# A change to a kernel

A Trainium2 kernel in raw Bass. Each change is traced through the code before it is run; then its result is given, and at the end why.

## The inputs

From the reference program:

~~~python
kernel_name = 'mk_seq_preln_d4_jaxref_r8_a78c78'
~~~

The reference program's inputs, by name, type and shape:

~~~text
L0_attn_x: float32 [16, 256, 128]
L0_attn_Wq: float32 [128, 1024]
L0_attn_Wk: float32 [128, 1024]
L0_attn_Wv: float32 [128, 1024]
L0_attn_Wg: float32 [128, 1024]
L0_attn_Wo: float32 [1024, 128]
L0_attn_w1: float32 [128, 342]
L0_attn_w2: float32 [128, 342]
L0_attn_w3: float32 [342, 128]
L0_attn_g_attn: float32 [128]
L0_attn_g_ffn: float32 [128]
L0_ffn_weight: float32 [128, 128]
L0_ffn_bias: float32 [128]
L1_attn_Wq: float32 [128, 128]
L1_attn_bq: float32 [128]
L1_attn_Wk: float32 [128, 128]
L1_attn_bk: float32 [128]
L1_attn_Wv: float32 [128, 128]
L1_attn_bv: float32 [128]
L1_attn_Wo: float32 [128, 128]
L1_attn_bo: float32 [128]
L1_ffn_wg: float32 [128, 8]
L1_ffn_w1: float32 [8, 128, 512]
L1_ffn_b1: float32 [8, 512]
L1_ffn_w2: float32 [8, 512, 128]
L1_ffn_b2: float32 [8, 128]
L2_attn_Wq: float32 [128, 128]
L2_attn_Wk: float32 [128, 128]
L2_attn_Wv: float32 [128, 128]
L2_attn_Wo: float32 [128, 128]
L2_ffn_ln1_g: float32 [128]
L2_ffn_ln1_b: float32 [128]
L2_ffn_w1: float32 [512, 128]
L2_ffn_b1: float32 [512]
L2_ffn_ln2_g: float32 [512]
L2_ffn_ln2_b: float32 [512]
L2_ffn_w2: float32 [128, 512]
L2_ffn_b2: float32 [128]
L3_attn_ln_gamma: float32 [128]
L3_attn_ln_beta: float32 [128]
L3_attn_W_in: float32 [128, 512]
L3_attn_b_in: float32 [512]
L3_attn_conv_w: float32 [4, 256]
L3_attn_conv_b: float32 [256]
L3_attn_W_x: float32 [256, 96]
L3_attn_W_dt: float32 [64, 256]
L3_attn_b_dt: float32 [256]
L3_attn_A_log: float32 [256, 16]
L3_attn_D: float32 [256]
L3_attn_W_out: float32 [256, 128]
L3_attn_b_out: float32 [128]
L3_ffn_router_w: float32 [128, 8]
L3_ffn_router_b: float32 [8]
L3_ffn_w1: float32 [8, 128, 512]
L3_ffn_b1: float32 [8, 512]
L3_ffn_w2: float32 [8, 512, 128]
L3_ffn_b2: float32 [8, 128]
L3_ffn_ln_g: float32 [128]
L3_ffn_ln_b: float32 [128]
~~~

## The kernel

This version passes the check below. Parts that the changes do not touch are left out, as marked.

~~~python
from contextlib import ExitStack
import concourse.bass as bass
import numpy as np
from concourse import mybir
F32 = mybir.dt.float32
BF16 = mybir.dt.bfloat16
I32 = mybir.dt.int32
U32 = mybir.dt.uint32
ALU = mybir.AluOpType
ACT = mybir.ActivationFunctionType
AXX = mybir.AxisListType.X
ds = bass.ds
P = 128
SEQ = 256
NSEQ = 16
NTILE = NSEQ * SEQ // P
# ... lines 17 to 21 left out
def wait_apart(eng, g, sem, value):
# ... lines 23 to 25 left out
    if eng is g.pool:
        eng.tensor_tensor(scrap, g.ones[:, 0:1], g.ones[:, 0:1], ALU.mult)
# ... lines 28 to 52 left out
def constants():
    c = {}
    t = np.arange(P)
# ... lines 56 to 58 left out
    same = (t // blk) == (u // blk)
    mid = np.where(same & (loc_t >= half) & (loc_u >= half) & (u <= t), 1.0, 0.0)
    mid -= np.where(same & (loc_t < half) & (loc_u < half) & (u > t), 1.0, 0.0)
    upto = np.where(u <= t, 1.0, 0.0)
    def from_to(a, b):
        return np.where((t.T >= a) & (t.T < b), 1.0, 0.0).reshape(P, 1)
    both = [from_to(half, blk), from_to(blk, blk + half)]
    first = both + [from_to(half, P), from_to(blk + half, P)]
    second = both + [from_to(0, half), from_to(0, blk + half)]
    c["gate_sums"] = np.stack([np.concatenate([mid] + ends, 1) for ends in (first, second)], 1)
# ... lines 69 to 74 stand in the diff
    spare = np.zeros((E_N * CAP1, ROW), np.int32)
    spare[:, P] = RESULTS + np.arange(E_N * CAP1)
    c["spare_rows"] = spare.view(np.float32)
    c["expert_order"] = np.broadcast_to(8.0 - np.arange(8), (P, 8))
    freq = np.exp(np.arange(0, 8, 2, dtype=np.float32) * np.float32(-np.log(10000.0) / 8))
    ang = (np.arange(SEQ, dtype=np.float32)[:, None] * freq).T
    rope = np.zeros((HD, RH, SEQ), np.float32)
    rope[0::2], rope[1::2] = np.cos(ang)[:, None, :], -np.sin(ang)[:, None, :]
    c["rope"] = rope.reshape(P, SEQ)
    c["max_rows"] = np.where((u % 64 < 24) & (u % 8 == np.arange(8)), 1.0, 0.0)
    r = u - DR
    c["part_sum"] = np.where((r >= 0) & (r < 3 * NS) & (r % NS == np.arange(NS)), 1.0, 0.0)
    c["part_signs"] = np.concatenate([np.where((r >= n * NS) & (r < 3 * NS), -1.0, 0.0) for n in (1, 2)], 1)
    own = np.where(t <= u, 0.0, -3e38)
    c["causal"] = np.concatenate([own, np.zeros((P, P)), own], 1)
    return {k: np.ascontiguousarray(v if v.dtype == np.int32 else v.astype(np.float32)) for k, v in c.items()}
# ... lines 91 to 94 left out
def load(nc, g):
    g.loaded = nc.alloc_semaphore("loaded")
    sig = Signals(nc, "load")
    sb = Space(nc, "load")
# ... lines 99 to 102 left out
    with nc.Block() as block:
# ... lines 104 to 108 left out
        def _(pool):
            pool.memset(g.ident[:, :], 0.0).then_inc(made, 1)
            pool.memset(g.neg_half[:, :], -0.5)
            pool.memset(g.ones[:, :], 1.0)
            pool.memset(g.zeros[:, :], 0.0)
            pool.wait_ge(made, 1)
            pool.affine_select(out=g.ident[:, :], in_=g.ident[:, :], compare_op=ALU.not_equal, fill=1.0,
# ... lines 116 to 126 left out
class Norm:
    def __init__(self, g, sb, sig, eps2=None):
# ... lines 129 to 134 left out
    def vector(self, dve):
# ... lines 136 to 139 left out
        if self.eps2 is None:
# ... lines 141 to 149 left out
    def gpsimd(self, pool):
# ... lines 151 to 153 left out
        if self.eps2 is not None:
# ... lines 155 to 162 left out
    def __init__(self, g, sb, sig, n=2):
# ... lines 164 to 179 left out
def gla(nc, g):
    sb, sig = Space(nc, "gla"), Signals(nc, "gla")
    pb = g.pb
    QK, PREP, EX, SC, OB = (pb[0], pb[2]), (pb[1], pb[7]), pb[3], pb[4:6], pb[6]
    R = range(2)
# ... lines 185 to 234 left out
        before = ORDER[i]
# ... lines 236 to 242 left out
    def pe_item(pe, s, k, item):
# ... lines 244 to 250 left out
        if kind == "h":
            pe.wait_ge(hn_ready, s + 1)
            for t in range(2):
                ins = pe.transpose(PB[:, t * P:(t + 1) * P], hn[:, t, :], g.ident[:, :])
# ... lines 255 to 279 left out
    def act_item(act, s, k, item):
# ... lines 281 to 290 left out
        if kind == "k" or kind == "q":
            psum, done, summed = (k_psum, ksq_ready, kss_ready) if kind == "k" else (q_psum, qsq_ready, qss_ready)
# ... lines 293 to 297 left out
            act.activation(sq[:, :], PB[:, :], ACT.Square).then_inc(done, 1)
# ... lines 299 to 304 left out
    def dve_item(dve, s, k, item):
# ... lines 306 to 315 left out
        if kind == "k" or kind == "q":
            done, summed = (ksq_ready, kss_ready) if kind == "k" else (qsq_ready, qss_ready)
            dve.wait_ge(done, s * 4 + (c + 1))
            dve.tensor_reduce(ss[:, int(kind == "k"), c // 2, (c % 2) * 8:(c % 2 + 1) * 8],
                              sq[:, :].rearrange("p (h d) -> p h d", d=DK), AXX, ALU.add).then_inc(summed, 1)
        if kind == "v":
# ... lines 322 to 324 left out
            dve.tensor_tensor(chunk_out(vs[k], c).rearrange("p (h d) -> p h d", d=DK),
                              PB[:, :].rearrange("p (h d) -> p h d", d=DK),
                              rnk[:, c // 2, (c % 2) * 8:(c % 2 + 1) * 8].unsqueeze(2).broadcast_to([P, 8, DK]),
# ... lines 328 to 404 left out
    def dve_factors(dve, s, hp):
# ... lines 406 to 409 left out
        def factor(t, col, n):
            return e[:, t, P + col:P + col + n].unsqueeze(2).broadcast_to([P, n, 64])
        def of_tiles(col):
            return e[:, :, P + col:P + col + 1].broadcast_to([P, 2, 64])
# ... lines 414 to 422 left out
    def dve_seen(dve, s, hp):
        b = hp % 2
        wait_apart(dve, g, s_psum, at(s, hp))
        for hd in range(2):
            dve.copy_predicated(sT[b][:, hd, 0:2 * P], g.seen[:, :], SC[hd][:, 0:2 * P]).then_inc(sc_ready, 1)
# ... lines 428 to 432 left out
    def turns(eng, start, body, end):
        for step in range(HP):
            start(eng, step)
        body(eng, 0, 0, 1)
        with eng.Fori(0, NSEQ // 2 - 1) as i:
# ... lines 438 to 475 left out
    with nc.Block() as block:
# ... lines 477 to 482 left out
        def _(dve):
# ... lines 484 to 486 left out
            dve.tensor_copy(identb[:, :], g.ident[:, :])
            dve.tensor_tensor(heads[:, :], g.ident[:, 0:16], g.ident[:, 16:32], ALU.add).then_inc(headed, 1)
            dve.wait_ge(headed, 1)
            dve.tensor_tensor(heads[:, :], heads[:, :], g.ident[:, 32:48], ALU.add).then_inc(headed, 1)
            dve.wait_ge(headed, 2)
            dve.tensor_copy(sel[:, :, :], heads[:, :].unsqueeze(2).broadcast_to([P, HEADS, DK]))
            for b in R:
                for t in (sT[b],):
                    flat = t[tuple([slice(None)] * len(t.shape))]
                    ins = dve.memset(flat, 0.0)
# ... lines 497 to 504 left out
        def _(pool):
# ... lines 506 to 512 left out
            def scales(s):
                for j, out, summed, bounded, done in ((1, rnk[:, :, :], kss_ready, kmax_ready, rnk_ready),
# ... lines 515 to 518 left out
                    pool.tensor_tensor(out, ss[:, j, :, :], halves(g.neg_half[:, 0:2 * HEADS]), ALU.pow)\
                        .then_inc(done, 1)
# ... lines 521 to 531 left out
            nothing = halves(g.zeros[:, 0:2 * HEADS])
            with pool.Fori(0, NSEQ // 2) as i:
# ... lines 534 to 551 left out
def swiglu(nc, g):
    sb, sig = Space(nc, "ffn"), Signals(nc, "ffn")
# ... lines 554 to 574 left out
    with nc.Block() as block:
# ... lines 576 to 581 left out
        def _(dve):
# ... lines 583 to 633 left out
            with dve.Fori(0, NSEQ // 2 - 1) as i:
# ... lines 635 to 640 left out
        def _(pool):
            with pool.Fori(0, NSEQ // 2) as i:
# ... lines 643 to 647 left out
        def _(act):
# ... lines 649 to 666 left out
            with act.Fori(0, NSEQ // 2 - 1) as i:
# ... lines 668 to 670 left out
        def _(pe):
            pe.wait_ge(prep, 2)
            def tokens(i):
                for u in U:
# ... lines 675 to 677 left out
                    for h in range(2):
                        ins = pe.transpose(T[u][:, h * P:(h + 1) * P], hn[u][:, h, :], g.ident[:, :])
# ... lines 680 to 702 left out
            with pe.Fori(1, NSEQ // 2 - 1) as i:
# ... lines 704 to 713 left out
    def step(self, f, apart=None):
        for u in self.items:
            if self.n:
                if apart:
                    wait_apart(self.eng, apart, self.sems[u], self.i * self.per + self.n)
                else:
                    self.eng.wait_ge(self.sems[u], self.i * self.per + self.n)
            f(u).then_inc(self.sems[u], 1)
        self.n += 1
# ... lines 723 to 726 left out
        ins = dve.tensor_scalar(out[:, h, :], g.x[:, ds(s * (2 * P) + h * P, P)], mean_of(g, s * 2 + h),
                                scale_of(scale, s * 2 + h), ALU.subtract, ALU.mult)
    return ins
MX_STEPS = 12
def mx_quantise(chain, x, y, amax, sc, z, r, t, n):
# ... lines 732 to 735 left out
    def wide(ap):
        return ap.unsqueeze(2).broadcast_to([P, n, 32])
    chain.step(lambda u: dve.tensor_reduce(amax[u][:, :], blocks(x[u]), AXX, ALU.max, apply_absolute_value=True))
    chain.step(lambda u: dve.tensor_scalar(sc[u][:, :], amax[u][:, :], float(np.float32(1 / 7.5)) / 8, 1e-30 / 8,
# ... lines 740 to 754 left out
    def ties(u):
        for k in range(3):
            ins = dve.tensor_scalar(t[u][:, k, 0:w], z[u][:, k, 0:w], 0.5 * 2 ** k, float(2 ** k), ALU.is_ge, ALU.mult)
# ... lines 758 to 764 left out
def mx_linear(nc, g):
    sb, sig = Space(nc, "mx"), Signals(nc, "mx")
# ... lines 767 to 783 left out
    with nc.Block() as block:
        @block.vector
        def _(dve):
# ... lines 787 to 793 left out
            flat = [xn[u][:, :, :].rearrange("p a b -> p (a b)") for u in U]
            def quantised(i):
# ... lines 796 to 800 left out
                mx_quantise(ch, flat, y, amax, sc, z, r, t, 8)()
# ... lines 802 to 811 left out
            with dve.Fori(0, NSEQ // 2 - 1) as i:
# ... lines 813 to 819 left out
        def _(act):
            with act.Fori(0, NSEQ // 2) as i:
# ... lines 822 to 825 left out
        def _(pe):
            pe.wait_ge(wq_steps, MX_STEPS + 2)
            pe.transpose(T[0][:, 0:P], g.mx_w[:, :], g.ident[:, :]).then_inc(wT_psum, 1)
            pe.wait_ge(wT_ready, 1)
            def product(i):
                for u in U:
                    pe.wait_ge(steps[u], i * (MX_STEPS + 3) + MX_STEPS + 3)
                    for h in range(2):
                        ins = pe.transpose(T[u][:, h * P:(h + 1) * P], xn[u][:, h, :], g.ident[:, :])
                    ins.then_inc(xT_psum[u], 1)
                for u in U:
# ... lines 837 to 839 left out
                    for h in range(2):
                        o = O[u][:, h * P:(h + 1) * P]
                        pe.matmul(o, xT[u][:, h * P:(h + 1) * P], wT[:, :], start=True, stop=False)
                        ins = pe.matmul(o, g.ones[0:1, :], g.mx_b[:, :], start=False, stop=True)
                    ins.then_inc(o_psum[u], 1)
            product(0)
            with pe.Fori(1, NSEQ // 2) as i:
# ... lines 847 to 849 left out
def causal_attention(nc, g):
    sb, sig = Space(nc, "ca"), Signals(nc, "ca")
# ... lines 852 to 854 left out
    QS = float(P) ** -0.5
# ... lines 856 to 874 left out
    with nc.Block() as block:
        @block.vector
        def _(dve):
# ... lines 878 to 884 left out
            def attended(i, more=True):
# ... lines 886 to 892 left out
                for u in U:
                    dve.wait_ge(sm_ready[u], i + 1)
                    dve.tensor_reduce(mx[u][:, 0:1], sm[u][:, 0:P], AXX, ALU.max)
                    dve.tensor_reduce(mx[u][:, 1:2], sm[u][:, P:3 * P], AXX, ALU.max).then_inc(mx_ready[u], 1)
# ... lines 897 to 923 left out
            with dve.Fori(0, NSEQ // 2 - 1) as i:
# ... lines 925 to 930 left out
        def _(act):
# ... lines 932 to 936 left out
            def attended(i, more=True):
# ... lines 938 to 942 left out
                for u in U:
                    act.wait_ge(nmx_ready[u], i + 1)
                    act.activation(sm[u][:, 0:P], sm[u][:, 0:P], ACT.Exp, bias=mx[u][:, 0:1],
                                   accum_out=sums[u][:, 0:1])
                    act.activation(sm[u][:, P:3 * P], sm[u][:, P:3 * P], ACT.Exp, bias=mx[u][:, 1:2],
                                   accum_out=sums[u][:, 1:2]).then_inc(p_ready[u], 1)
# ... lines 949 to 954 left out
            with act.Fori(0, NSEQ // 2 - 1) as i:
# ... lines 956 to 958 left out
        def _(pe):
            def tokens(i):
                for u in U:
                    pe.wait_ge(xn_ready[u], i + 1)
                    for h in range(2):
                        ins = pe.transpose(B[u][3][:, h * P:(h + 1) * P], xn[u][:, h, :], g.ident[:, :])
                    ins.then_inc(xT_psum[u], 1)
            def attended(i, more=True):
                for u in U:
# ... lines 968 to 973 left out
                    for h in range(2):
                        o = B[u][2][:, h * P:(h + 1) * P]
                        pe.matmul(o, xT[u][:, h * P:(h + 1) * P], g.l1_Wv[:, :], start=True, stop=False)
                        ins = pe.matmul(o, g.ones[0:1, :], g.l1_bv[:, :], start=False, stop=True)
# ... lines 978 to 983 left out
                for u in U:
                    pe.wait_ge(p_ready[u], i + 1)
                    for j in range(3):
                        ins = pe.transpose(B[u][0][:, j * P:(j + 1) * P], sm[u][:, j * P:(j + 1) * P], g.ident[:, :])
# ... lines 988 to 1005 left out
            with pe.Fori(1, NSEQ // 2 - 1) as i:
                attended(i)
            attended(NSEQ // 2 - 1, False)
    sb.close()
    sig.close()
E_N, HID = 8, 512
HC = HID // P
GT = 4
NGROUP = NTILE // GT
TOKENS = NTILE * P
CAP1 = 2 * ((TOKENS + E_N - 1) // E_N)
# ... lines 1017 to 1022 stand in the diff
    norm = Norm(g, sb, sig)
    xn = [sb(f"xn{u}", [P, 2, P]) for u in U]
    xT = [sb(f"xT{u}", [P, SEQ]) for u in U]
    rows = [g.xT[:, :], sb("rows", [P, NTILE * ROW])[:, :]]
    lg = sb("lg", [P, NTILE * E_N])
    xn_ready, xT_psum, xT_ready, kept0, kept1, lg_psum, lg_ready = (
        sig("xn", 2), sig("xTp", 2), sig("xT", 2), sig("kept0", 2), sig("kept1", 2), sig("lgp", 2), sig("lg", 2))
    T = [g.pb[2 * u] for u in U]
    L = [g.pb[2 * u + 1] for u in U]
    a3 = [sb(f"a{k}", [P, NTILE, E_N]) for k in range(8)]
    b2 = [sb(f"b{k}", [P, NTILE]) for k in range(6)]
    total = sb("total", [P, 3, NTILE * E_N])
    done, exp_ready, oh_ready, cum_psum, cum_ready = sig("done"), sig("exp"), sig("oh"), sig("cump"), sig("cum")
# ... lines 1036 to 1051 stand in the diff
        return ap[:, :].unsqueeze(2).broadcast_to([P, NTILE, E_N])
    def per_expert(ap):
        return ap.unsqueeze(1).broadcast_to([P, NTILE, E_N])
    def row_ids(k):
        return rows[k].rearrange("p (t c) -> p t c", c=ROW)[:, :, P].bitcast(I32)
    with nc.Block() as block:
        @block.vector
        def _(dve):
            norm.vector(dve)
            for k in range(2):
                dve.tensor_copy(row_ids(k), g.ids[:, k, :])
            def logits(i):
# ... lines 1064 to 1068 left out
                for u in U:
                    dve.wait_ge(lg_psum[u], i + 1)
                    dve.tensor_copy(lg[:, ds(i * (4 * E_N) + u * 2 * E_N, 2 * E_N)], L[u][:, 0:2 * E_N])\
                        .then_inc(lg_ready[u], 1)
            logits(0)
            with dve.Fori(1, NSEQ // 2) as i:
                logits(i)
            n = [0]
            def step(ins):
                n[0] += 1
                ins.then_inc(done, 1)
                dve.wait_ge(done, n[0])
            for u in U:
                dve.wait_ge(lg_ready[u], NSEQ // 2)
            lg3 = lg[:, :].rearrange("p (t e) -> p t e", e=E_N)
            pr, oh1, oh2, tmp, val, hit, over, even = a3
            m, s1, p1, p2, w1, w2 = b2
            step(dve.tensor_reduce(m[:, :], lg3, AXX, ALU.max))
            step(dve.tensor_tensor(pr[:, :, :], lg3, per_tile(m), ALU.subtract))
            dve.tensor_scalar(base[:, :], g.expert_order[:, :], -float(cap), 8.0 * cap - 1.0, ALU.mult, ALU.add)
            dve.tensor_scalar(spare[:, :, :], g.ids[:, :, :], float(E_N * cap), None, ALU.add)
            dve.wait_ge(exp_ready, 1)
            step(dve.tensor_reduce(s1[:, :], pr[:, :, :], AXX, ALU.add))
            step(dve.reciprocal(s1[:, :], s1[:, :]))
            step(dve.tensor_tensor(pr[:, :, :], pr[:, :, :], per_tile(s1), ALU.mult))
            for oh, top in ((oh1, p1), (oh2, p2)):
                step(dve.tensor_reduce(top[:, :], pr[:, :, :], AXX, ALU.max))
                step(dve.tensor_tensor(tmp[:, :, :], pr[:, :, :], per_tile(top), ALU.is_equal))
                step(dve.tensor_tensor(tmp[:, :, :], tmp[:, :, :], per_expert(g.expert_order[:, :]), ALU.mult))
                step(dve.tensor_reduce(m[:, :], tmp[:, :, :], AXX, ALU.max))
                step(dve.tensor_tensor(oh[:, :, :], tmp[:, :, :], per_tile(m), ALU.is_equal))
                if oh is oh1:
                    step(dve.scalar_tensor_tensor(out=pr[:, :, :], in0=oh[:, :, :], scalar=-2.0, in1=pr[:, :, :],
                                                  op0=ALU.mult, op1=ALU.add))
            step(dve.tensor_tensor(m[:, :], p1[:, :], p2[:, :], ALU.add))
            step(dve.reciprocal(m[:, :], m[:, :]))
            step(dve.tensor_tensor(w1[:, :], p1[:, :], m[:, :], ALU.mult))
            step(dve.tensor_tensor(w2[:, :], p2[:, :], m[:, :], ALU.mult))
# ... lines 1107 to 1140 stand in the diff
            else:
                dve.tensor_copy(hit[:, :, :], oh1[:, :, :]).then_inc(oh_ready, 1)
            def queued(k, oh, wk, chosen, place):
                step(dve.tensor_tensor(chosen, chosen, oh[:, :, :], ALU.mult))
                step(dve.tensor_tensor(place, place, per_expert(base[:, :]), ALU.add))
                step(dve.tensor_tensor(place, place, chosen, ALU.mult))
                step(dve.tensor_reduce(ok[:, :], chosen, AXX, ALU.add))
                step(dve.tensor_reduce(m[:, :], place, AXX, ALU.add))
                step(dve.tensor_tensor(g.gate[:, k, :], wk[:, :], ok[:, :], ALU.mult))
                step(dve.tensor_scalar(ok[:, :], ok[:, :], -1.0, 1.0, ALU.mult, ALU.add))
# ... lines 1151 to 1153 left out
            for k in range(2):
                dve.wait_ge(cum_psum, k + 1)
                step(dve.tensor_copy(total[:, 0, :], tot_bank[:, 0:256]))
                step(dve.tensor_copy(total[:, 2, :], cum_bank[:, 0:256]))
                tv = total[:, :, :].rearrange("p k (t e) -> p k t e", e=E_N)
                for e in range(E_N):
                    ins = dve.tensor_tensor_scan(tv[:, 1, :, e], tv[:, 0, :, e], g.zeros[:, 0:NTILE], 0.0,
                                                 ALU.add, ALU.add)
                step(ins)
                step(dve.tensor_copy(small[1 + k][:, :], tv[:, 1, NTILE - 1, :]))
                step(dve.tensor_tensor(total[:, 1, :], total[:, 1, :], total[:, 0, :], ALU.subtract))
                place = total[:, 2, :].rearrange("p (t e) -> p t e", e=E_N)
                step(dve.tensor_tensor(total[:, 2, :], total[:, 2, :], total[:, 1, :], ALU.add))
                if k:
                    step(dve.tensor_tensor(place, place, per_expert(small[1][:, :]), ALU.add))
                if not by_weight:
                    step(dve.tensor_scalar(tmp[:, :, :], place, cap + 0.5, None, ALU.is_le))
                    queued(k, (oh1, oh2)[k], (w1, w2)[k], tmp[:, :, :], place)
                elif k == 0:
                    step(dve.tensor_tensor(place2[:, :], total[:, 2, :], flat(over), ALU.mult))
                else:
                    step(dve.tensor_scalar(tmp[:, :, :], place, cap + 0.5, None, ALU.is_le))
                    step(dve.tensor_tensor(tmp[:, :, :], tmp[:, :, :], even[:, :, :], ALU.mult))
                    step(dve.tensor_tensor(place, place, tmp[:, :, :], ALU.mult))
                    step(dve.tensor_tensor(place2[:, :], place2[:, :], total[:, 2, :], ALU.add))
                    step(dve.tensor_tensor(over[:, :, :], over[:, :, :], tmp[:, :, :], ALU.add))
                    for j in range(2):
                        step(dve.tensor_copy(tmp[:, :, :], over[:, :, :]))
                        step(dve.tensor_copy(total[:, 2, :], place2[:, :]))
                        queued(j, (oh1, oh2)[j], (w1, w2)[j], tmp[:, :, :], place)
                dve.tensor_copy(small[3][:, :], small[1][:, :]).then_inc(cum_ready, 1)
        @block.gpsimd
        def _(pool):
            norm.gpsimd(pool)
            with pool.Fori(0, NSEQ // 2) as i:
# ... lines 1189 to 1204 left out
        def _(act):
            with act.Fori(0, NSEQ // 2) as i:
# ... lines 1207 to 1215 left out
            act.wait_ge(done, 2)
            act.activation(flat(a3[0]), flat(a3[0]), ACT.Exp).then_inc(exp_ready, 1)
        @block.tensor
        def _(pe):
            with pe.Fori(0, NSEQ // 2) as i:
                for u in U:
                    pe.wait_ge(xn_ready[u], i + 1)
                    for h in range(2):
                        ins = pe.transpose(T[u][:, h * P:(h + 1) * P], xn[u][:, h, :], g.ident[:, :])
                    ins.then_inc(xT_psum[u], 1)
                for u in U:
                    pe.wait_ge(xT_ready[u], i + 1)
                    for h in range(2):
                        o = L[u][:, h * E_N:(h + 1) * E_N]
                        ins = pe.matmul(o, xT[u][:, h * P:(h + 1) * P], w[:, :], start=True, stop=bias is None)
                        if bias is not None:
# ... lines 1232 to 1241 stand in the diff
                    pe.wait_ge(cum_ready, 1)
                oh = flat((a3[6], a3[7])[k] if by_weight else (a3[1], a3[2])[k])
                pe.matmul(cum_bank[:, 0:256], g.upto[:, :], oh, start=True, stop=True)
                pe.matmul(tot_bank[:, 0:256], g.ones[:, :], oh, start=True, stop=True).then_inc(cum_psum, 1)
    sb.close()
    sig.close()
def experts(nc, g, name, w1, b1, w2, b2, last, cap, queue, results):
    sb, sig = Space(nc, name), Signals(nc, name)
    TILES = cap // P
    HT = TILES // 2
    W = HT * P
    N = 2 * E_N
# ... lines 1254 to 1270 left out
    with nc.Block() as block:
        @block.sync
        def _(sp):
            for e in range(E_N):
# ... lines 1275 to 1291 left out
        def _(pool):
# ... lines 1293 to 1302 left out
            with pool.Fori(0, NGROUP) as i:
# ... lines 1304 to 1315 left out
        def _(pe):
            def turned(u):
# ... lines 1318 to 1321 left out
                for t in range(HT):
                    ins = pe.transpose(T[u % 2][:, t * P:(t + 1) * P], x[e % XR][:, half * HT + t, 0:P], g.ident[:, :])
# ... lines 1324 to 1341 left out
            turned(0)
            for u in range(N + 1):
                if u + 1 < N:
                    turned(u + 1)
# ... lines 1346 to 1350 left out
        def _(dve):
            def turned(u):
# ... lines 1353 to 1356 left out
            def result(u):
# ... lines 1358 to 1360 left out
                dve.tensor_tensor(y[u % YR][:, :, :], Y[u % 2][:, 0:W].rearrange("p (t d) -> p t d", d=P),
                                  b2[:, u // 2, :].unsqueeze(1).broadcast_to([P, HT, P]), ALU.add).then_inc(y_ready, 1)
            turned(0)
            for u in range(N + 1):
                if u + 1 < N:
                    turned(u + 1)
                if u:
                    result(u - 1)
            flat = acc[:, :, :].rearrange("p t d -> p (t d)")
            for i in range(NGROUP):
# ... lines 1371 to 1400 left out
                if last:
# ... lines 1402 to 1408 left out
                    dve.tensor_tensor(acc[:, :, :], acc[:, :, :],
                                      g.l3_ln_g[:, :].unsqueeze(1).broadcast_to([P, GT, P]), ALU.mult)\
                        .then_inc(ln_ready, 1)
                    dve.wait_ge(ln_ready, i * 4 + 2)
                    dve.tensor_tensor(acc[:, :, :], acc[:, :, :],
                                      g.l3_ln_b[:, :].unsqueeze(1).broadcast_to([P, GT, P]), ALU.add)\
                        .then_inc(ln_ready, 1)
                    dve.wait_ge(ln_ready, i * 4 + 3)
                    dve.tensor_tensor(g.x[:, cols], flat, g.x[:, cols], ALU.add).then_inc(ln_ready, 1)
# ... lines 1418 to 1424 left out
def router3(nc, g):
    router(nc, g, "r3", g.r3_w, g.r3_b, True, CAP3, g.queue3)
def experts3(nc, g):
    experts(nc, g, "e3", g.e3_w1, g.e3_b1, g.e3_w2, g.e3_b2, True, CAP3, g.queue3, g.results3)
# ... lines 1429 to 1438 left out
        step = places[1] - places[0] if len(places) > 1 else 1
# ... lines 1440 to 1445 left out
def rope_attention(nc, g):
    sb, sig = Space(nc, "ra"), Signals(nc, "ra")
    norm = Norm(g, sb, sig)
    fin = Finish(g, sb, sig, 1)
    SC = float(HD) ** -0.5
    R = range(3)
# ... lines 1452 to 1481 left out
    def pe_tokens(pe, n):
# ... lines 1483 to 1485 left out
        for h in range(2):
            ins = pe.transpose(PR[0][:, h * P:(h + 1) * P], xn[:, h, :], g.ident[:, :])
# ... lines 1488 to 1515 left out
    def pe_scores(pe, s, k, p, a):
# ... lines 1517 to 1521 left out
        for t in range(2):
            out = SB[a][:, t * 256:(t + 1) * 256]
            pe.matmul(out, kk[k][rows, p, t * P:(t + 1) * P], qz[k][rows, p, :], start=True, stop=False)
            ins = pe.matmul(out, max_of[every, p:p + 1].broadcast_to([64, P]), neg[k][every, :],
# ... lines 1526 to 1537 left out
    def pe_heads(pe, s):
        pe.wait_ge(cs0_ready, s + 1)
        pe.wait_ge(cs1_ready, s + 1)
        for t in range(2):
            for a in range(4):
                ins = pe.transpose(PR[t][:, a * P:(a + 1) * P], cs[:, a, t * P:(t + 1) * P], g.ident[:, :])
        ins.then_inc(ct_psum, 1)
    def pe_normalised(pe, s):
        pe.wait_ge(cn_ready, s + 1)
        for t in range(2):
            ins = pe.transpose(PR[0][:, t * P:(t + 1) * P], cn[:, t, :], g.ident[:, :])
# ... lines 1549 to 1567 left out
        for step in range(RP):
# ... lines 1569 to 1606 left out
    def dve_rotate(dve, n):
# ... lines 1608 to 1610 left out
        dve.tensor_tensor(halves(qk[:, :]), halves(PR[1][:, :]),
                          g.rope[:, :].unsqueeze(1).broadcast_to([P, 2, SEQ]), ALU.mult).then_inc(rope_ready, 1)
    def dve_maxima(dve, n, p):
        for a in range(2):
            dve.wait_ge(m_psum, n * RH + (2 * p + a + 1))
            dve.tensor_reduce(mx[:, :, a, p], halves(MX[a]), AXX, ALU.max).then_inc(mx_ready, 1)
# ... lines 1617 to 1629 left out
    def dve_divided(dve, s):
# ... lines 1631 to 1636 left out
        for t in range(2):
            ins = dve.tensor_tensor(cn[:, t, :].rearrange("p (h d) -> p h d", h=RH), views[t][:, :, 0:HD],
                                    rinv[:, t, :].unsqueeze(2).broadcast_to([P, RH, HD]), ALU.mult)
# ... lines 1640 to 1655 left out
        for step in range(RP):
# ... lines 1657 to 1704 left out
        for step in range(RP):
# ... lines 1706 to 1722 left out
    def turns(eng, start, body, end):
        start(eng)
        body(eng, 0, 0, True, True)
        with eng.Fori(0, (NSEQ - 4) // 3) as i:
# ... lines 1727 to 1731 left out
    with nc.Block() as block:
        @block.sync
        def _(sp):
            def spread(n, k):
                D = g.rope_rows[k]
                ready = (hi_ready, mid_ready, low_ready)
                for part, side, (at, many, step) in WRITES:
                    sp.wait_ge(ready[part], n + 1)
                    rows = D[side, at:at + (many - 1) * step + 1:step].rearrange("j r c -> r j c")
                    sp.dma_start(rows, parts[part][:, side * 256:(side + 1) * 256].unsqueeze(1)
                                 .broadcast_to([P, many, 256])).then_inc(written, 16)
# ... lines 1743 to 1745 left out
                for side, to in ((1, kk[k]), (0, qz[k])):
                    rows = D[side].rearrange("j (r a p) c -> a (j r) p c", a=2, p=RP)
                    for a in range(2):
                        sp.dma_start(to[64 * a:64 * a + KR, :, :], rows[a]).then_inc(copied, 16)
# ... lines 1750 to 1756 left out
        def _(dve):
# ... lines 1758 to 1761 left out
            dve.tensor_copy(identb[:, :], g.ident[:, :]).then_inc(zeroed, 1)
# ... lines 1763 to 1766 left out
        def _(pool):
# ... lines 1768 to 1780 left out
            with pool.Fori(1, NSEQ) as n:
# ... lines 1782 to 1792 left out
def ternary_mlp(nc, g):
    sb, sig = Space(nc, "tm"), Signals(nc, "tm")
# ... lines 1795 to 1801 left out
    unit = sb("unit", [P, 2])
# ... lines 1803 to 1822 left out
    with nc.Block() as block:
        @block.vector
        def _(dve):
            norm.vector(dve)
            n = [0]
            def step(ins):
                n[0] += 1
                ins.then_inc(prep, 1)
                dve.wait_ge(prep, n[0])
# ... lines 1832 to 1848 left out
            dve.tensor_copy(scale[:, :], unit[:, :]).then_inc(w_ready, 1)
# ... lines 1850 to 1927 left out
        def _(pe):
            pe.wait_ge(prep, 1)
            pe.matmul(g.pb[7][:, 0:2], g.ones[:, :], part[:, :], start=True, stop=True).then_inc(sum_psum, 1)
# ... lines 1931 to 1937 left out
            pe.matmul(g.pb[5][:, 0:P], g.ones[0:1, :], g.l2_b2[:, :], start=False, stop=True).then_inc(fold_psum, 1)
            pe.wait_ge(prep, 16)
            def tokens(i):
                for u in U:
                    pe.wait_ge(xn_ready[u], i + 1)
                    for h in range(2):
                        ins = pe.transpose(B[u][0][:, h * P:(h + 1) * P], xn[u][:, h, :], g.ident[:, :])
                    ins.then_inc(xT_psum[u], 1)
            def mlp(i, more=True):
# ... lines 1947 to 1962 left out
                for u in U:
                    pe.wait_ge(a2_ready[u], i + 1)
                    for h in range(2):
                        ins = pe.matmul(B[u][3][:, h * 256 + W2:h * 256 + W2 + 1], a2s[u][:, h * P:(h + 1) * P],
                                        g.ones[:, 0:1], start=True, stop=True)
# ... lines 1968 to 1970 left out
            with pe.Fori(1, NSEQ // 2 - 1) as i:
# ... lines 1972 to 1977 left out
def mamba(nc, g):
    sb, sig = Space(nc, "mb"), Signals(nc, "mb")
    st, mv = sb("st", [P, 2, 6]), sb("mv", [P, 4])
    R = range(2)
# ... lines 1982 to 2149 left out
    def pe_prepare(pe, s, k, stage):
        if stage == 0:
# ... lines 2152 to 2154 left out
            for h in range(2):
                ins = pe.transpose(TB[:, h * P:(h + 1) * P], xn[:, h, :], g.ident[:, :])
# ... lines 2157 to 2161 left out
        if stage in (1, 2):
# ... lines 2163 to 2166 left out
            ins = pe.matmul(UB[:, c * 256:c * 256 + 3], g.ident[:, :], edge[:, c, 0:3], start=False, stop=True)
# ... lines 2168 to 2185 left out
        if stage == 7:
            pe.wait_ge(rest_ready, s + 1)
            for h in range(2):
                ins = pe.transpose(TB[:, h * P:(h + 1) * P], xd[:, h * P:(h + 1) * P], g.ident[:, :])
            ins.then_inc(bT_psum, 1)
        if stage == 6:
            pe.wait_ge(du_ready, s + 1)
            pe.wait_ge(bT_ready, s + 1)
            for h in range(2):
                for c in range(ND):
                    ins = pe.transpose(TB[:, h * DI + c * P:h * DI + (c + 1) * P], z[:, c, h * P:(h + 1) * P],
                                       g.ident[:, :])
# ... lines 2198 to 2206 left out
    def dve_read(dve, s, grp):
# ... lines 2208 to 2211 left out
        dve.tensor_tensor(hc[grp % 2][:, :, :, :], hs[grp % 2][:, :, :, :],
                          RC[grp % 2][:, :].rearrange("p (n t) -> p n t", n=2).unsqueeze(2)
                          .broadcast_to([P, 2, ND, SEQ]), ALU.mult).then_inc(hc_ready, 1)
# ... lines 2215 to 2259 left out
    def pe_inputs(pe, s, n):
# ... lines 2261 to 2263 left out
        for c in range(ND):
            for h in range(2):
                ins = pe.transpose(DB[n % 2][:, c * 256 + h * P:c * 256 + (h + 1) * P],
                                   w[n % RH][:, h, c * P:(c + 1) * P], g.ident[:, :])
        ins.then_inc(dbu_psum, 1)
    def pe_broadcast(pe, s, k, grp):
        if grp == 0:
            pe.wait_ge(bc_ready, s + 1)
        for j in range(2):
            col = 2 * grp + j
            ins = pe.matmul(RC[grp % 2][:, j * 256:(j + 1) * 256], sel[:, col:col + 1].broadcast_to([P, P]),
                            bc[k][:, :], start=True, stop=True)
        ins.then_inc(bc_psum, 1)
    def pe_sum(pe, s, grp):
# ... lines 2278 to 2280 left out
        for j in range(2):
            n = 2 * grp + j
            ins = pe.matmul(YB[:, :], g.ident[:, :], hc[grp % 2][:, j, :, :].rearrange("p c t -> p (c t)"),
                            start=(n == 0), stop=(n == NS - 1))
        ins.then_inc(y_psum, 1)
    def pe_out(pe, s, k):
# ... lines 2287 to 2289 left out
        for h in range(2):
# ... lines 2291 to 2293 left out
            ins = pe.matmul(o, g.ones[0:1, :], g.b_out[:, :], start=False, stop=True)
# ... lines 2295 to 2300 left out
    def turns(start, body, end):
        def run(eng):
            start(eng)
            body(eng, 0, 0, 1)
            with eng.Fori(0, NSEQ // 2 - 1) as i:
# ... lines 2306 to 2314 left out
    def dve_body(dve, s, k, nxt):
        for n in range(NS):
# ... lines 2317 to 2323 left out
            if n == GATE and nxt is not None:
# ... lines 2325 to 2334 left out
            if nxt is not None and n in DVE_WHEN:
# ... lines 2336 to 2353 left out
    def act_body(act, s, k, nxt):
        for n in range(NS):
            if n == 0 and nxt is not None:
# ... lines 2357 to 2359 left out
            elif nxt is not None:
# ... lines 2361 to 2363 left out
            if nxt is not None and n in ACT_WHEN:
                for stage in ACT_WHEN[n]:
                    act_prepare(act, nxt, 1 - k, stage)
            if nxt is None and n == 4:
# ... lines 2368 to 2378 left out
    def pe_body(pe, s, k, nxt):
        for n in range(NS):
            if n + 2 < NS:
                pe_inputs(pe, s, n + 2)
            elif nxt is not None:
# ... lines 2384 to 2387 left out
            if n % 2 == 0 and n:
# ... lines 2389 to 2391 left out
                elif nxt is not None:
# ... lines 2393 to 2395 left out
            if nxt is not None and n in PE_WHEN:
# ... lines 2397 to 2477 left out
    sig = Signals(nc, "store")
# ... lines 2479 to 2488 left out
def program(nc, ins, consts, out):
    g = Globals()
    ctx = ExitStack()
    with ctx:
        def sb(name, shape, dt=F32):
            return ctx.enter_context(nc.sbuf_tensor(name, shape, dt))
# ... lines 2495 to 2499 left out
        g.ident, g.neg_half, g.ones = sb("ident", [P, P]), sb("neg_half", [P, NTILE]), sb("ones", [P, P])
        g.scrap, g.waits, g.pool = sb("scrap", [P, 64]), 0, nc.gpsimd
        g.zeros, g.xT, g.gate = sb("zeros", [P, NTILE]), sb("rows_or_y", [P, NTILE * ROW]), sb("gate", [P, 2, NTILE])
        def dram(name, rows, cols):
            return nc.dram_tensor(name, (rows, cols), F32, kind="Internal").ap()
        g.queue1, g.queue3 = dram("queue1", E_N * CAP1 + RESULTS, ROW), dram("queue3", E_N * CAP3 + RESULTS, ROW)
        g.results1, g.results3 = dram("results1", RESULTS + E_N * CAP1, P), dram("results3", RESULTS + E_N * CAP3, P)
# ... lines 2507 to 2511 left out
            g.loads.append((t[tuple([slice(None)] * len(shape))], src))
            return t
        def whole(t):
            return t[tuple([slice(None)] * len(t.shape))]
        def column(name, v):
            n = v.shape[0]
            return weight(name, v.rearrange("(p k) -> p k", k=1), [n, 1])
        def row(name, v):
            return weight(name, v.rearrange("(a n) -> a n", a=1), [1, v.shape[0]])
# ... lines 2521 to 2526 stand in the diff
        g.Wq = weight("Wq", ins["L0_attn_Wq"], [P, HEADS * DK])
        g.Wk = weight("Wk", ins["L0_attn_Wk"], [P, HEADS * DK])
        g.Wv = weight("Wv", ins["L0_attn_Wv"], [P, HEADS * DK])
        g.Wg = weight("Wg", ins["L0_attn_Wg"], [P, HEADS * DK])
        g.Wo = weight("Wo", ins["L0_attn_Wo"].rearrange("(c p) n -> p c n", p=P), [P, HP, P])
        g.w1 = weight("w1", ins["L0_attn_w1"], [P, DFF])
        g.w2 = weight("w2", ins["L0_attn_w2"], [P, DFF])
        g.w3 = weight("w3", ins["L0_attn_w3"].rearrange("(c p) n -> p c n", p=FW), [FW, FC, P])
        g.g_attn = column("g_attn", ins["L0_attn_g_attn"])
        g.g_ffn = column("g_ffn", ins["L0_attn_g_ffn"])
        g.ids = const("ids")
# ... lines 2538 to 2544 left out
        def spread(name, v):
            return weight(name, v.rearrange("(a n) -> a n", a=1).broadcast_to([P, v.shape[0]]), [P, v.shape[0]])
        g.l1_bo = spread("l1_bo", ins["L1_attn_bo"])
        def expert_weights(name, w1, b1, w2, b2):
            return (weight(name + "_w1", w1.rearrange("e p h -> p e h"), [P, E_N, HID]),
                    weight(name + "_b1", b1, [P, E_N, HC]),
                    weight(name + "_w2", w2.rearrange("e (c p) d -> p e c d", p=P), [P, E_N, HC, P]),
                    weight(name + "_b2", b2.rearrange("(a e) d -> a e d", a=1).broadcast_to([P, E_N, P]), [P, E_N, P]))
        g.r1_w = weight("r1_w", ins["L1_ffn_wg"], [P, E_N])
        g.e1_w1, g.e1_b1, g.e1_w2, g.e1_b2 = expert_weights("e1", *(ins["L1_ffn_" + n] for n in ("w1", "b1", "w2", "b2")))
        g.moe_loads, g.loads = g.loads[-4:], g.loads[:-4]
        g.r3_w, g.r3_b = weight("r3_w", ins["L3_ffn_router_w"], [P, E_N]), row("r3_b", ins["L3_ffn_router_b"])
        g.e3_w1, g.e3_b1, g.e3_w2, g.e3_b2 = g.e1_w1, g.e1_b1, g.e1_w2, g.e1_b2
        g.expert_loads = [(whole(g.e3_w1), ins["L3_ffn_w1"].rearrange("e p h -> p e h")),
                          (whole(g.e3_b1), ins["L3_ffn_b1"]),
                          (whole(g.e3_w2), ins["L3_ffn_w2"].rearrange("e (c p) d -> p e c d", p=P)),
                          (whole(g.e3_b2), ins["L3_ffn_b2"].rearrange("(a e) d -> a e d", a=1)
                           .broadcast_to([P, E_N, P]))]
# ... lines 2563 to 2584 left out
        for to, rows in ((g.queue1, E_N * CAP1), (g.queue3, E_N * CAP3)):
            g.loads.append(tuple(a[0:rows, :].rearrange("(p j) c -> p (j c)", p=P) for a in (to, consts["spare_rows"])))
        for to in (g.results1, g.results3):
            g.loads.append((to[0:RESULTS, :].rearrange("(j p) c -> p j c", p=P),
                            consts["empty"].unsqueeze(1).broadcast_to([P, RESULTS // P, P])))
# ... lines 2590 to 2592 left out
def laid_out(inputs):
    a = {k: np.asarray(v) for k, v in inputs.items()}
    def down(v):
        return v.reshape(-1, P).T
    for n in ("L1_ffn_b1", "L3_ffn_b1"):
        a[n] = a[n].reshape(E_N, HC, P).transpose(2, 0, 1)
    for n in ("L2_attn_Wq", "L2_attn_Wk", "L2_attn_Wv", "L2_attn_Wo"):
        a[n] = a[n].T
    for n in ("L2_attn_Wq", "L2_attn_Wk"):
        a[n] = np.repeat(a[n].reshape(P, P // 2, 2)[:, :, 0], 2, axis=1)[:, rope_order()]
# ... lines 2603 to 2610 left out
def kernel(**inputs):
# ... lines 2612 to 2614 left out
    arrays, ins, consts = {}, {}, {}
    for name, a in laid_out(inputs).items():
        a = np.ascontiguousarray(a)
        arrays[f"in_{name}"] = a
        ins[name] = nc.dram_tensor(f"in_{name}", a.shape, mybir.dt.from_np(a.dtype), kind="ExternalInput").ap()
# ... lines 2620 to 2626 left out
~~~

## The check

Each version is built for the chip and then run in the instruction-level simulator with its race detector on. The run must end, and the outputs must be finite and agree with the reference within bounds. A version can fail by a data race, a semaphore race, a deadlock, NaN or inf, wrong values, a read of memory that it has not written, or a refusal by the build. The simulator fills memory that was never written with NaN and refuses most reads of bytes that still belong to an earlier tile.

## Change 1, to the kernel above

~~~diff
--- before.py
+++ after.py
@@ -69,6 +69,7 @@
     seen = (t >= u).astype(np.int32)
     c["seen"] = np.concatenate([seen, seen], 1).astype(np.int32)
     c["upto"] = upto
+    c["same_expert"] = np.where(t % E_N == u % E_N, 1.0, 0.0)
     ids = np.arange(RESULTS).reshape(2, NTILE, P).transpose(2, 0, 1)
     c["ids"] = ids
     c["empty"] = np.zeros((P, P))
@@ -1017,6 +1018,7 @@
 CAP3 = int(TOKENS * 1.5 / E_N)
 ROW = P + 1
 RESULTS = 2 * TOKENS
+CANDS = 3
 def router(nc, g, name, w, bias, by_weight, cap, queue):
     sb, sig = Space(nc, name), Signals(nc, name)
     U = range(2)
@@ -1036,16 +1038,18 @@
     hit_ready, cnt_psum = sig("hit"), sig("cntp")
     slots_ready, sent = sig("slots"), nc.alloc_semaphore(f"{name}_sent")
     small = [sb(f"s{k}", [P, E_N]) for k in range(4)]
-    bit, prefix, cand, keep = [sb(f"i{k}", [P, E_N], I32) for k in range(4)]
-    worth = sb("worth", [P, E_N])
-    hits, ones = sb("hits", [P, E_N], BF16), sb("ones", [P, P], BF16)
+    unit, cand, keep = sb("unit", [P, CANDS], I32), sb("cand", [P, CANDS], I32), sb("keep", [P, CANDS])
+    prefix, gain = sb("prefix", [P, 1], I32), sb("gain", [P, 1], I32)
+    worth, counts = sb("worth", [P, CANDS]), sb("counts", [P, CANDS])
+    by_expert, seen, limit = sb("by_expert", [P, 2 * P]), sb("seen", [P, CANDS, 2 * P]), sb("limit", [P, E_N])
+    val_ready, turned_psum, found, limit_psum = sig("val"), sig("turned"), sig("found"), sig("limitp")
     base = sb("base", [P, E_N])
     place2 = sb("place2", [P, NTILE * E_N])
     ok, spare = sb("ok", [P, NTILE]), sb("spare", [P, 2, NTILE])
     slot = [sb(f"slot{k}", [P, NTILE], U32) for k in range(2)]
     cum_bank, tot_bank, cnt_bank = g.pb[4], g.pb[5], g.pb[6]
-    BITS = 30
-    PER_BIT = 6
+    STEPS = 15
+    PER_STEP = 6
     def flat(ap):
         return ap[:, :, :].rearrange("p t e -> p (t e)")
     def per_tile(ap):
@@ -1107,34 +1111,40 @@
             if by_weight:
                 step(dve.tensor_tensor(val[:, :, :], oh1[:, :, :], per_tile(w1), ALU.mult))
                 step(dve.tensor_tensor(tmp[:, :, :], oh2[:, :, :], per_tile(w2), ALU.mult))
-                step(dve.tensor_tensor(val[:, :, :], val[:, :, :], tmp[:, :, :], ALU.add))
-                step(dve.memset(prefix[:, :], 0))
-                step(dve.memset(bit[:, :], 1 << (BITS - 1)))
-                step(dve.memset(worth[:, :], float(1 << BITS)))
-                step(dve.tensor_copy(ones[:, :], g.ones[:, :]))
+                dve.tensor_tensor(val[:, :, :], val[:, :, :], tmp[:, :, :], ALU.add).then_inc(val_ready, 1)
+                dve.memset(prefix[:, :], 0)
+                for j in range(CANDS):
+                    dve.memset(unit[:, j:j + 1], (j + 1) << (2 * STEPS - 2))
+                step(dve.memset(worth[:, :], float(1 << (2 * STEPS - 2))))
+                dve.wait_ge(turned_psum, 1)
+                step(dve.tensor_copy(by_expert[:, :], cnt_bank[:, 0:2 * P]))
                 so_far = n[0]
-                with dve.Fori(0, BITS) as b:
+                with dve.Fori(0, STEPS) as b:
                     def after(k):
-                        dve.wait_ge(done, b * PER_BIT + (so_far + k))
-                    dve.tensor_tensor(cand[:, :], prefix[:, :], bit[:, :], ALU.bitwise_or).then_inc(done, 1)
+                        dve.wait_ge(done, b * PER_STEP + (so_far + k))
+                    dve.tensor_tensor(cand[:, :], prefix[:, 0:1].broadcast_to([P, CANDS]), unit[:, :],
+                                      ALU.bitwise_or).then_inc(done, 1)
                     after(1)
-                    dve.tensor_tensor(hit[:, :, :], val[:, :, :], per_expert(cand[:, :].bitcast(F32)), ALU.is_ge)\
-                        .then_inc(done, 1)
-                    after(2)
-                    with nc.allow_low_precision(reason="counts up to 32 are exact in bf16"):
-                        dve.tensor_reduce(hits[:, :], hit[:, :, :].rearrange("p t e -> p e t"), AXX, ALU.add)\
-                            .then_inc(hit_ready, 1)
-                    dve.tensor_scalar(bit[:, :], bit[:, :], 1, None, ALU.logical_shift_right).then_inc(done, 1)
-                    dve.tensor_scalar(worth[:, :], worth[:, :], 0.5, None, ALU.mult).then_inc(done, 1)
-                    after(4)
+                    for j in range(CANDS):
+                        ins = dve.tensor_scalar(seen[:, j, :], by_expert[:, :], cand[:, j:j + 1].bitcast(F32), 0.0,
+                                                ALU.is_ge, ALU.add, accum_out=counts[:, j:j + 1])
+                    ins.then_inc(hit_ready, 1)
+                    dve.tensor_scalar(unit[:, :], unit[:, :], 2, None, ALU.logical_shift_right).then_inc(done, 1)
                     dve.wait_ge(cnt_psum, b + 1)
-                    dve.scalar_tensor_tensor(out=keep[:, :], in0=cnt_bank[:, 0:E_N], scalar=CAP3 - 0.5,
+                    dve.scalar_tensor_tensor(out=keep[:, :], in0=tot_bank[:, 0:CANDS], scalar=CAP3 - 0.5,
                                              in1=worth[:, :], op0=ALU.is_ge, op1=ALU.mult).then_inc(done, 1)
+                    after(3)
+                    dve.tensor_scalar(worth[:, :], worth[:, :], 0.25, None, ALU.mult).then_inc(done, 1)
+                    with nc.allow_low_precision(reason="up to three times a power of two is exact"):
+                        dve.tensor_reduce(gain[:, :], keep[:, :], AXX, ALU.add).then_inc(done, 1)
                     after(5)
-                    dve.tensor_tensor(prefix[:, :], prefix[:, :], keep[:, :], ALU.bitwise_or).then_inc(done, 1)
+                    dve.tensor_tensor(prefix[:, :], prefix[:, :], gain[:, :], ALU.bitwise_or).then_inc(done, 1)
                     after(6)
-                n[0] = so_far + BITS * PER_BIT
-                thr = per_expert(prefix[:, :].bitcast(F32))
+                n[0] = so_far + STEPS * PER_STEP
+                dve.tensor_copy(small[0][:, 0:1], g.zeros[:, 0:1]).then_inc(found, 1)
+                dve.wait_ge(limit_psum, 1)
+                step(dve.tensor_copy(limit[:, :], cnt_bank[:, 0:E_N]))
+                thr = per_expert(limit[:, :])
                 step(dve.tensor_tensor(over[:, :, :], val[:, :, :], thr, ALU.is_gt))
                 dve.tensor_tensor(even[:, :, :], val[:, :, :], thr, ALU.is_equal).then_inc(oh_ready, 1)
                 dve.wait_ge(oh_ready, 1)
@@ -1232,10 +1242,18 @@
                             ins = pe.matmul(o, g.ones[0:1, :], bias[:, :], start=False, stop=True)
                     ins.then_inc(lg_psum[u], 1)
             if by_weight:
-                with pe.Fori(0, BITS) as b:
+                pe.wait_ge(val_ready, 1)
+                for h in range(2):
+                    ins = pe.transpose(cnt_bank[:, h * P:(h + 1) * P], flat(a3[4])[:, h * P:(h + 1) * P],
+                                       g.ident[:, :])
+                ins.then_inc(turned_psum, 1)
+                with pe.Fori(0, STEPS) as b:
                     pe.wait_ge(hit_ready, b + 1)
-                    pe.matmul(cnt_bank[:, 0:E_N], ones[:, :], hits[:, :], start=True, stop=True)\
+                    pe.matmul(tot_bank[:, 0:CANDS], g.same_expert[:, :], counts[:, :], start=True, stop=True)\
                         .then_inc(cnt_psum, 1)
+                pe.wait_ge(found, 1)
+                pe.transpose(cnt_bank[:, 0:P], prefix[:, 0:1].bitcast(F32).broadcast_to([P, P]), g.ident[:, :])\
+                    .then_inc(limit_psum, 1)
             pe.wait_ge(oh_ready, 1)
             for k in range(2):
                 if k:
@@ -2521,6 +2539,7 @@
         def const(name, dt=F32):
             return weight("c_" + name, consts[name], list(consts[name].shape), dt)
         g.gate_sums, g.seen = const("gate_sums"), const("seen", I32)
+        g.same_expert = const("same_expert")
         g.causal, g.upto, g.expert_order = const("causal"), const("upto"), const("expert_order")
         g.part_sum, g.part_signs = const("part_sum"), const("part_signs")
         g.rope, g.max_rows = const("rope"), const("max_rows")
~~~

### Trace

1. The diff, hunk by hunk.
 - `constants()`: new `same_expert`, [128,128].
 - `CANDS = 3`.
 - Router buffers: the old `bit`, `hits` and bf16 `ones` go; `unit`, `cand`, `keep`, `prefix`, `gain`, `worth`, `counts`, `by_expert`, `seen`, `limit` are declared; semaphores `val`, `turned`, `found`, `limitp` come in; `STEPS = 15`, `PER_STEP = 6`.
 - DVE threshold search: two bits per trip, three candidates, reading pb[6] and pb[5].
 - PE: two transposes into pb[6], 15 matmuls into pb[5], one transpose into pb[6].
 - `program`: `g.same_expert` is loaded.

2. Constant. The code uses `upto = np.where(u <= t, ...)` and reshapes `t.T` to (P,1), so t and u broadcast to [128,128]. `t % E_N == u % E_N` is symmetric, so use as lhsT does not matter. `E_N` is a module name set before `constants()` is called, as `spare_rows` also needs. `const("same_expert")` goes through `weight`, which appends to `g.loads` well before `g.moe_loads, g.loads = g.loads[-4:], g.loads[:-4]`, so that slice still takes the four expert weights. The printed path fills the constant; the load's counting lines are left out.

3. Space. New router bytes per partition: `by_expert` 1024, `seen` 3072, some tens more, less 256 for `ones`; 512 globally. The total cannot be formed from the printed lines.

4. Layout of the transpose. `pr, oh1, oh2, tmp, val, hit, over, even = a3`, so `a3[4]` is `val`. `flat` gives column t*8+e; half h takes columns h*128..h*128+127. After transposition, partition q holds expert q%8 (128 is a multiple of 8) and columns are the 128 tokens of a tile. `by_expert[:, 0:256]` therefore holds two tiles of one expert per partition. `same_expert` sums the 16 partitions of one expert, covering all 32 tiles. Counts per partition are at most 256 and totals at most 4096, exact in fp32.

5. Is `val` complete when PE reads it? The add carries `.then_inc(val_ready, 1)` and PE has `pe.wait_ge(val_ready, 1)`. Its own input `tmp` came from a `step`. The second transpose carries `turned_psum`; the Trainium skill's TensorE page states that matmuls complete in program order, so 1 covers both halves. DVE waits for 1 before copying pb[6]. PE does not touch pb[6] again until `found`.

6. Start values. The memsets of `prefix` and the three `unit` columns have no increment; the memset of `worth` after them is a `step`. The skill's PSUM page calls the VectorE queue strict FIFO, and there are two further instructions, each with a `done` wait (the `worth` memset and the copy), before `cand` reads them. The shift 2*15-2 = 28 gives 1, 2, 3 times 2^28; 805306368 fits int32. `worth` is 2^28.

7. Trip b=0. `cand` makes done +1; `after(1)` meets it. Three `tensor_scalar` read `by_expert` and `cand`, the last incrementing `hit_ready` to 1. The shift of `unit` is +2; its earlier reader, `cand`, has finished. PE waits `hit_ready` 1, multiplies, raises `cnt_psum` to 1. DVE waits for 1, writes `keep` (+3). `after(3)` precedes both the overwrite of `worth` (+4) and the read of `keep` by the reduce (+5). `after(5)` precedes the OR (+6). Six increments match `PER_STEP`.

8. Middle trip b=7: waits are so_far+42+k, `hit_ready` 8, `cnt_psum` 8; unit is 1,2,3 times 2^14 and worth 2^14. Last, b=14: unit is 1,2,3, worth 1, done ends at so_far+90, equal to `n[0] = so_far + STEPS * PER_STEP`. Can done reach a value early? All increments are DVE's, in sequence; no other engine increments it in the printed lines.

9. Could a trip overwrite what PE still reads? `counts` is rewritten after `after(6)`, which follows the `cnt_psum` wait, so the matmul has ended. Could PE rewrite pb[5] while `keep` reads? The next matmul needs `hit_ready` b+2, issued after `after(6)`, hence after `keep`. No bank collision there. Does the third accumulation's `hit_ready` cover the earlier two `counts` columns? FIFO on the same engine, last instruction carries it.

10. Arithmetic. Are the three candidates monotone? Larger candidates keep fewer tokens, so the sum of `keep` is the digit times `worth`: 0, 1, 2 or 3 times 2^(28-2b), exact in fp32 and landing in empty bits of `prefix`. The largest pattern is 0x3FFFFFFF, below 2.0 as a float, so no NaN arises, and weights are at most 1. `CAP3` is 768, compared at 767.5. The previous search halved before use from 2^30; this one starts at 2^28 and divides after use, which agrees with the digit.

11. Operands. `tensor_scalar` takes the [P,1] candidate as a per-partition scalar bitcast to F32, with `accum_out`; add serves as reduction, giving the count. `keep` reads only one PSUM tensor, `worth` being in SBUF, which suits the PSUM page's limit. The int32 reduce is inside `allow_low_precision`. Bitwise operations have int32 on both inputs. All operands start at partition 0.

12. Return. The copy into `small[0]` sits after the last `after(6)`, so `found` follows the final `prefix`. PE's transpose of `prefix` broadcast over 128 columns gives out[i,j] = prefix[j]; columns 0..7 are experts 0..7. A stride-0 stationary operand already appears as `sel[...].broadcast_to([P, P])`. The pb[6] copy to `by_expert` was waited long before. `limit_psum` gates `limit`, and its `step` gates `thr`.

13. Does exactness of `is_equal` survive? Both transposes are fp32 against an identity, so values pass unchanged. The largest threshold meeting the count is itself one of the weights, or 0 when too few tokens chose the expert, as the `even` logic needs.

14. End of PE. `oh_ready` follows the last read of pb[5], so the later 256-column write to tot_bank is ordered. `hit` is now unread on the by-weight path.

15. Forecast: no fault found. The riskiest new access is the pb[5] count read per trip, closed by `dve.wait_ge(cnt_psum, b + 1)` with `after(6)`. What remains open is the unseen space total and builder acceptance of the int32 reduction and accumulation. A pass is expected.

Verdict before the run: it passes the check (chance of passing: 84 in 100).

### Result

The version passed the check. It also gave the right result on a Trainium2 chip.

## Why change 1 passed

A near version failed with a data race:

~~~text
RaceCondition: Single-core race (core 0)
WRITE(r3_seen) without proper synchronization with prior op WRITE(r3_seen) which is DVE instruction #5072, but this WRITE is only synchronized with DVE instructions through #5071.
[cut]
~~~

From that version to this one:

~~~diff
--- before.py
+++ after.py
@@ -1042,5 +1042,5 @@
     prefix, gain = sb("prefix", [P, 1], I32), sb("gain", [P, 1], I32)
     worth, counts = sb("worth", [P, CANDS]), sb("counts", [P, CANDS])
-    by_expert, seen, limit = sb("by_expert", [P, 2 * P]), sb("seen", [P, 2 * P]), sb("limit", [P, E_N])
+    by_expert, seen, limit = sb("by_expert", [P, 2 * P]), sb("seen", [P, CANDS, 2 * P]), sb("limit", [P, E_N])
     val_ready, turned_psum, found, limit_psum = sig("val"), sig("turned"), sig("found"), sig("limitp")
     base = sb("base", [P, E_N])
@@ -1127,5 +1127,5 @@
                     after(1)
                     for j in range(CANDS):
-                        ins = dve.tensor_scalar(seen[:, :], by_expert[:, :], cand[:, j:j + 1].bitcast(F32), 0.0,
+                        ins = dve.tensor_scalar(seen[:, j, :], by_expert[:, :], cand[:, j:j + 1].bitcast(F32), 0.0,
                                                 ALU.is_ge, ALU.add, accum_out=counts[:, j:j + 1])
                     ins.then_inc(hit_ready, 1)
~~~

The place most easily broken is the unrolled loop of three compares inside each trip: `for j in range(CANDS):` issues three `dve.tensor_scalar` back to back, with only the last carrying `.then_inc(hit_ready, 1)` and no wait between them. That holds only because no two write the same bytes: each takes its own `seen[:, j, :]` and its own `counts[:, j:j + 1]`, out of `sb("seen", [P, CANDS, 2 * P])`.

The near version had one `seen` of `[P, 2 * P]`, written whole by every j. Its message names WRITE(r3_seen) against a prior WRITE(r3_seen) by DVE instruction #5072, synchronised only through #5071. Those are likely two neighbouring compares of one trip, since nothing else printed writes `seen`. So the rule, which comes from the message, is that the checker wants proper synchronization, a wait or an explicit drain, between two DVE writes of the same bytes, queue order notwithstanding. Nothing reads `seen`; the conflict is on scratch output only.

Across trips, the next write of `seen` comes after `dve.wait_ge(cnt_psum, b + 1)`, whose matmul waited for `hit_ready` from the last compare, and after `after(6)`. The counts reach PE by that same `hit_ready`, and PE's rewrite of `tot_bank` follows the read by `keep`.

The trace in hindsight. No single step decided it: steps 7 to 9 close the per-trip chain, but none examines the output `seen[:, j, :]`, the place where the near version broke. Of the compares' two outputs, step 9 looks only at `counts` and relies on "FIFO on the same engine", which was never tested against `seen`.

Step 12 is true in "already appears as `sel[...].broadcast_to([P, P])`", but as a near precedent only: there `sel` is the stationary operand of a matmul, here the broadcast `prefix` is that of a `pe.transpose`.

Step 3's open space total and step 15's doubts on the int32 reduce and `accum_out` are settled: the build accepted them, and the chip's result was right.

To carry over. When a loop unrolled on DVE issues several instructions with one semaphore increment at the end and no wait or explicit drain between them, check that every output, unread scratch included, has its own bytes per instruction, as `seen[:, j, :]` has here.
